# A change to a kernel

A Trainium2 kernel in raw Bass. Each change is traced through the code before it is run; then its result is given, and at the end why.

## The inputs

The reference program's inputs, by name, type and shape:

~~~text
x: float32 [16, 256, 512]
ctx_1024: float32 [16, 256, 512]
g_xattn: float32 [1]
g_ffn: float32 [1]
L0_xattn_igate_w: float32 [8, 1536]
L0_xattn_igate_b: float32 [8]
L0_xattn_fgate_w: float32 [8, 1536]
L0_xattn_fgate_b: float32 [8]
L0_xattn_ln_scale: float32 [512]
L0_ffn_router_w: float32 [16, 512]
L0_ffn_expert_gate: float32 [16, 512, 256]
L0_ffn_expert_up: float32 [16, 512, 256]
L0_ffn_expert_down: float32 [16, 256, 512]
L0_ffn_shared_gate: float32 [512, 512]
L0_ffn_shared_up: float32 [512, 512]
L0_ffn_shared_down: float32 [512, 512]
~~~

## The kernel

This version passes the check below. Parts that the changes do not touch are left out, as marked.

~~~python
from contextlib import ExitStack
import concourse.bass as bass
from concourse import mybir
F32 = mybir.dt.float32
F32R = mybir.dt.float32r
BF16 = mybir.dt.bfloat16
I32 = mybir.dt.int32
U32 = mybir.dt.uint32
ALU = mybir.AluOpType
ACT = mybir.ActivationFunctionType
AX_X = mybir.AxisListType.X
P = 128
B, S, D = 16, 256, 512
NH, DH = 8, 64
E, I = 16, 256
IS = 512
PARTS = ((0, 0), (0, 1), (1, 0))
FG = 32
TOPK = 2
T = B * S
ST = S // P
NT = T // P
DC = D // P
IC = I // P
SC = IS // P
# ... lines 26 to 31 left out
TILES = (T * TOPK + E * (P - 1)) // P
# ... lines 33 to 38 stand in the diff
    def __init__(self, sem, per=1, start=0):
        self.sem, self.per, self.start = sem, per, start
    def upto(self, n, k=None):
        value = n * self.per + (self.per if k is None else k)
        if isinstance(value, int) and value <= 0:
            return 0
        return value + self.start
class Item:
    def __init__(self, i, offset):
        self.i, self.offset = i, offset
        self.n = i * 2 + offset
        self.half = i + offset // 2
        self.par = offset % 2
    def __add__(self, k):
        return Item(self.i, self.offset + k)
def flamingo_kernel(nc, x, ctx_in, g_xattn, g_ffn, igate_w, igate_b, fgate_w, fgate_b, ln_scale,
# ... lines 55 to 57 left out
    c_tok = ctx_in.rearrange("b (j p) d -> b p j d", p=P)
# ... lines 59 to 64 stand in the diff
        def event(name, per=1, start=0):
            return Event(stack.enter_context(nc.semaphore(name)), per, start)
        bank = [stack.enter_context(nc.psum_tensor(f"bank{n}", [P, 512], F32)) for n in range(8)]
        TP, SM, MB, QK, HO, FF = bank[0], bank[1], bank[2:4], bank[4:6], bank[6], bank[7]
        GU = [FF, TP, FF, FF]
# ... lines 70 to 74 left out
        ones_b = sb("ones_b", [P, P], BF16)
# ... lines 76 to 87 left out
        tanh_g = sb("tanh_g", [P, 2])
        EW = DC * 2 * I + IC * D
        w_ring = sb("w_ring", [P, RING, 2, EW], F32R)
        w_gu = w_ring[:, :, :, 0:DC * 2 * I].rearrange("p r h (c i) -> p r h c i", c=DC)
        w_dn = w_ring[:, :, :, DC * 2 * I:EW].rearrange("p r h (c d) -> p r h c d", c=IC)
# ... lines 93 to 98 stand in the diff
        v_aug = area[1][:, 0:2 * ST * NH * VW].rearrange("p (a j h w) -> p a j h w", a=2, j=ST, h=NH)
        xn = sb("xn", [P, D])
        xnT = area[0][:, 0:2 * DC * S].rearrange("p (a c s) -> p a c s", a=2, c=DC)
        ctxT = sb("ctxT", [P, 2, DC, S])
# ... lines 103 to 126 left out
        x2_stat = sb("x2_stat", [P, ST, 6])
# ... lines 128 to 133 stand in the diff
        x2nT = sb("x2nT", [P, 2, DC, S], F32R)
        logit_row = sb("logit_row", [2 * E, S])
# ... lines 136 to 142 left out
        taken = sb("taken", [P, 2, E], BF16)
# ... lines 144 to 147 left out
        silu_t = sb("silu_t", [P, S])
        sh_act = sb("sh_act", [P, 2, S])
        sh_actT = sb("sh_actT", [P, 2, SC, S], F32R)
        base_out = sb("base_out", [P, NT, D])
# ... lines 152 to 154 left out
        all_w = sb("all_w", [P, B, ST * TOPK])
        count = sb("count", [P, E])
# ... lines 157 to 168 left out
        y_slot = sb("y_slot", [P, B * ST * TOPK], U32)
        first_tab = sb("first_tab", [1, E], I32)
# ... lines 171 to 175 left out
        act_aT = sh_actT[:, :, 0:2, :]
        stage = [area[k][:, 0:EW] for k in range(2)]
# ... lines 178 to 187 stand in the diff
        stood = event("stood")
# ... lines 189 to 229 left out
        x2lo_made = event("x2lo_made", ST)
        sh_hi_made = event("sh_hi_made", SC)
        sh_lo_made = event("sh_lo_made", SC)
        shared_hi_in = event("shared_hi_in")
        shared_in = event("shared_in")
        router_made = event("router_made")
# ... lines 236 to 243 left out
        chosen_made = event("chosen_made", 3)
        ranks_made = event("ranks_made")
        place_step = event("place_step", 3)
        slots_made = event("slots_made")
        scattered = [event(f"scattered{k}", 16 * ST * TOPK) for k in range(2)]
        sh_made = event("sh_made", SC)
        sh_tanh_made = event("sh_tanh_made", SC)
        sh_silu_made = event("sh_silu_made", SC)
        sh_act_made = event("sh_act_made", SC)
        sh_down_made = event("sh_down_made", ST)
        base_made = event("base_made", ST)
        counts_made = event("counts_made")
        table_step = event("table_step")
# ... lines 257 to 262 left out
        expert_dma = [event(f"expert_dma{k}", 48) for k in range(2)]
        expert_hi_in = event("expert_hi_in")
        expert0_hi_in = event("expert0_hi_in")
        expert_in = event("expert_in")
        xt_in = [event(f"xt_in{k}", 16) for k in range(XRING)]
        xt_turned = event("xt_turned")
# ... lines 269 to 271 left out
        gu_made = event("gu_made")
        act_tanh_made = event("act_tanh_made")
        act_silu_made = event("act_silu_made")
        act_made = event("act_made")
        act_turned = event("act_turned")
        actT_made = event("actT_made")
# ... lines 278 to 288 stand in the diff
        N_SHARED = 3
        def apart(eng):
            eng.sem_inc(stood.sem, 1)
        block = stack.enter_context(nc.Block())
        @block.sync
        def _(sp):
# ... lines 295 to 312 left out
            def load_next(b, more=True):
                sp.wait_ge(ctxT_made.sem, ctxT_made.upto(b.n - 2))
                apart(sp)
                sp.wait_ge(v_made.sem, v_made.upto(b.n - 2))
                apart(sp)
                load_ctx(b)
                if more:
                    sp.wait_ge(x_in[b.par].sem, x_in[b.par].upto(b.half))
                    apart(sp)
                    load_x(b + 2)
# ... lines 323 to 333 stand in the diff
            sp.wait_ge(pads_made.sem, pads_made.upto(0))
            with sp.Fori(0, E // 2) as e:
                row = sp.value_load(pad_tab[0:1, bass.ds(e, 1)], min_val=0, max_val=DUMP - P)
                sp.dma_start(routed_x[bass.ds(row, P), :], zeros[:, :]).then_inc(padded.sem, 16)
            sp.dma_start(routed_x[DUMP:DUMP + P, :], zeros[:, :]).then_inc(padded.sem, 16)
            sp.wait_ge(tables_made.sem, tables_made.upto(0))
            for par in range(2):
                sp.wait_ge(scattered[par].sem, scattered[par].upto(B // 2 - 1))
            sp.wait_ge(padded.sem, padded.upto(3 * E // 4))
            sp.wait_ge(padded_by_pool.sem, padded_by_pool.upto(E // 4 - 1))
            for n in range(XRING):
                load_tile(n, n)
            with sp.Fori(1, TILES // XRING) as lap:
                for k in range(XRING):
                    n = lap * XRING + k
# ... lines 349 to 361 stand in the diff
            made = [0]
# ... lines 363 to 437 left out
            def load_first(e):
                pool.wait_ge(pv_made.sem, pv_made.upto(B - 1))
                if e == 0:
                    pool.wait_ge(x2_made.sem, x2_made.upto(B - 1))
                load_expert(e, e)
# ... lines 443 to 447 left out
            def step(t, ahead=True, front=True, attend=True, route=True, rest=True):
                N, F, A, G, H = t + 2, t + 1, t, t + -1, t + -2
                if route:
                    h_stats(G)
                if route:
                    x2_stats(G)
                if rest and route:
                    scatter(H)
                if front:
                    values(F)
                if ahead:
                    stats(N)
# ... lines 460 to 465 stand in the diff
            stats(Item(0, 0))
# ... lines 467 to 471 left out
            for t in range(3, B - 3):
                step(Item(0, t))
# ... lines 474 to 485 stand in the diff
            pool.wait_ge(expert_in.sem, expert_in.upto(0))
            g.tensor_tensor(w_ring[:, 1, 1, :], stage[1], w_ring[:, 1, 0, :], ALU.subtract
                            ).then_inc(expert_in.sem, 1)
            load_expert(2, 0)
            pool.wait_ge(expert_in.sem, expert_in.upto(1))
            load_expert(3, 1)
            pool.wait_ge(tables_made.sem, tables_made.upto(0))
            def split_expert(e, k, lap):
                used = pool.value_load(first_tab[0:1, bass.ds(e - 1, 1)], min_val=0, max_val=TILES)
# ... lines 495 to 501 left out
                g.tensor_tensor(w_ring[:, k, 1, :], stage[k], w_ring[:, k, 0, :], ALU.subtract
                                ).then_inc(expert_in.sem, 1)
            with pool.Fori(1, E // 2 - 1) as lap:
                for k in range(2):
                    split_expert(lap * 2 + k, k, lap)
                    pool.wait_ge(expert_in.sem, expert_in.upto(lap * 2 + k))
                    apart(pool)
# ... lines 509 to 530 stand in the diff
            small = [
# ... lines 532 to 548 left out
            def turn_ctx(b, j):
# ... lines 550 to 552 left out
                turn_out(j, ctxT[:, b.par]).then_inc(ctxT_made.sem, 1)
            def turn_x(b, j):
                act.wait_ge(xn_turned.sem, xn_turned.upto(b.n, j + 1))
# ... lines 556 to 562 stand in the diff
                act.wait_ge(row_step.sem, row_step.upto(b.n - 1))
                s.activation(f_row[FG:, :], SM[FG:FG + NH, 0:S], ACT.Abs, bias=gate_bias[FG:FG + NH, :]
                             ).then_inc(f_abs_made.sem, 1)
            def log_gates(b):
                act.wait_ge(f_abs_made.sem, f_abs_made.upto(b.n))
                s.activation(f_row[FG:, :], f_row[FG:, :], ACT.Exp, scale=-1.0).then_inc(f_exp_made.sem, 1)
# ... lines 569 to 579 left out
            def head(b, h):
# ... lines 581 to 586 left out
                s.activation(decay[:, k, S:TRI], MB[k][:, S:TRI], ACT.Exp,
                             bias=key_log[:, b.par, 1, h:h + 1], scale=-1.0).then_inc(decay_made.sem, 1)
            def router(b):
                act.wait_ge(router_made.sem, router_made.upto(b.n))
                s.copy(logit_row[:, :], SM[0:2 * E, 0:S]).then_inc(logit_row_made.sem, 1)
            def top(b):
                act.wait_ge(gap_made.sem, gap_made.upto(b.n))
                s.activation(gap_exp[:, :], gap[:, :], ACT.Exp).then_inc(gap_exp_made.sem, 1)
# ... lines 595 to 601 stand in the diff
                s.copy(sh_actT[:, 0, m, :], sh_act[:, m % 2, :]).then_inc(sh_hi_made.sem, 1)
            def pad_rows():
                act.wait_ge(pads_made.sem, pads_made.upto(0))
                with act.Fori(E // 2, 3 * E // 4) as e:
                    row = act.value_load(pad_tab[0:1, bass.ds(e, 1)], min_val=0, max_val=DUMP - P)
                    act.dma_start(routed_x[bass.ds(row, P), :], zeros[:, :]).then_inc(padded.sem, 16)
            def piece(k):
                act.wait_ge(weights_in.sem, weights_in.upto(N_SHARED - 1))
                at = slice(k * SHARED_PIECE, (k + 1) * SHARED_PIECE)
# ... lines 611 to 616 stand in the diff
                    keep(H, 1)
                if attend:
# ... lines 619 to 649 left out
                if split:
# ... lines 651 to 657 stand in the diff
                if route:
# ... lines 659 to 666 left out
                if front:
# ... lines 668 to 692 stand in the diff
            step(Item(0, 2))
            for t in range(3, B - 3):
                step(Item(0, t))
            step(Item(0, B - 3))
# ... lines 697 to 707 stand in the diff
            def tanh_gate(t):
                act.wait_ge(gu_made.sem, gu_made.upto(t.n))
                s.activation(act_t[:, t.par, :], bank[2 + t.par][:, 0:I], ACT.Tanh, scale=0.5
                             ).then_inc(act_tanh_made.sem, 1)
            def copy_y(t):
                act.wait_ge(y_made.sem, y_made.upto(t.n))
# ... lines 714 to 733 left out
            for n in range(2, TILES - 2):
                expert_step(Item(0, n))
# ... lines 736 to 741 stand in the diff
            pe.wait_ge(pool_const.sem, FIRST_CONSTS)
# ... lines 743 to 745 left out
            for c in range(DC):
                last = tr(SM[:, (3 * DC + c) * 16:(3 * DC + c + 1) * 16],
# ... lines 748 to 750 left out
            def turn_tile(src):
                for c in range(DC):
                    last = tr(TP[:, c * P:(c + 1) * P], src[:, c * P:(c + 1) * P], ident[:, :])
# ... lines 754 to 762 left out
            def turn_ctx(b, j):
                pe.wait_ge(c_in[b.par].sem, c_in[b.par].upto(b.half))
# ... lines 765 to 771 stand in the diff
# ... lines 772 to 774 left out
            def gates_pe(b):
# ... lines 776 to 778 left out
                for c in range(2 * DC):
                    src = (xnT if c < DC else ctxT)[:, b.par, c % DC, :]
                    last = mm(SM[0:FG + NH, 0:S], gate_wT[:, c, :], src, start=(c == 0), stop=(c == 2 * DC - 1))
# ... lines 782 to 824 left out
            def rank(b, front, attend):
                pe.wait_ge(chosen_made.sem, chosen_made.upto(b.n, 2))
                if front:
                    pe.wait_ge(gates_read.sem, gates_read.upto(b.n + 3))
                elif attend:
                    pe.wait_ge(key_made.sem, key_made.upto(b.n + 2))
                mm(SM[:, 0:E], before_b[:, :], chosen[:, 0, :], start=True, stop=False)
                mm(SM[:, 0:E], ones_b[:, :], taken[:, b.par, :], start=False, stop=True)
                mm(SM[:, E:2 * E], before_b[:, :], chosen[:, 1, :], start=True, stop=False)
                mm(SM[:, E:2 * E], ones_b[:, :], taken_mid[:, :], start=False, stop=True
                   ).then_inc(ranks_made.sem, 1)
# ... lines 836 to 853 left out
            def shared(b, m):
                pe.wait_ge(shared_in.sem, shared_in.upto(SHARED_PIECES - 1))
                pe.wait_ge(x2lo_made.sem, x2lo_made.upto(b.n))
                if m == 0:
                    pe.wait_ge(base_made.sem, base_made.upto(b.n - 1))
                elif m > 1:
                    pe.wait_ge(sh_act_made.sem, sh_act_made.upto(b.n, 1 if m == 2 else 3))
                for at, w in ((0, sh_gate), (S, sh_up)):
                    for c in range(DC):
                        for p, (w_part, x_part) in enumerate(PARTS):
                            last = mm(GU[m][:, at:at + S], w[:, w_part, c, m * P:(m + 1) * P], x2nT[:, x_part, c, :],
                                      start=(c + p == 0), stop=(c == DC - 1 and p == 2))
                last.then_inc(sh_made.sem, 1)
            def shared_down(b, j):
                pe.wait_ge(sh_act_made.sem, sh_act_made.upto(b.n))
                if j:
                    pe.wait_ge(base_made.sem, base_made.upto(b.n, j))
                for m in range(SC):
                    pe.wait_ge(sh_lo_made.sem, sh_lo_made.upto(b.n, m + 1))
                    for p, (w_part, x_part) in enumerate(PARTS):
                        last = mm(FF[:, :], sh_actT[:, x_part, m, j * P:(j + 1) * P], sh_down[:, w_part, m, :],
                                  start=(m + p == 0), stop=(m == SC - 1 and p == 2))
# ... lines 876 to 885 stand in the diff
                    spread(A, 1)
                if rest:
# ... lines 888 to 916 left out
                if route:
# ... lines 918 to 924 stand in the diff
# ... lines 925 to 927 left out
                if rest:
                    shared_down(H, 1)
                if attend:
# ... lines 931 to 959 stand in the diff
            step(Item(0, 2))
# ... lines 961 to 964 left out
            step(Item(0, B - 1), front=False)
            drain(Item(0, B - 1), Item(0, B - 2))
# ... lines 967 to 973 stand in the diff
                for c in range(DC):
                    last = tr(bank[t.par][:, c * P:(c + 1) * P], xt[:, k, c * P:(c + 1) * P], ident[:, :])
                last.then_inc(xt_turned.sem, 1)
            def expert_of(t):
                return pe.value_load(expert_tab[0:1, bass.ds(t.n, 1)], min_val=0, max_val=E - 1)
            def gate_up(t, e, slot):
                pe.wait_ge(expert_in.sem, e + 1)
# ... lines 981 to 1022 left out
            for n in range(2, TILES - 2):
# ... lines 1024 to 1029 stand in the diff
            def base_tile(b, j):
                return base_out[:, bass.ds(b.n * ST + j, 1), :].rearrange("p a d -> p (a d)")
# ... lines 1032 to 1182 left out
            def top(b):
                dve.wait_ge(logits_made.sem, logits_made.upto(b.n))
                apart(dve)
                for j in range(ST):
                    v.max(top8[:, j, :], logits[:, j, :]).then_inc(top_step.sem, 1)
                for j in range(ST):
                    dve.wait_ge(top_step.sem, top_step.upto(b.n, j + 1))
                    apart(dve)
                    v.max_index(top8_at[:, j, :], top8[:, j, :], logits[:, j, :]).then_inc(top_step.sem, 1)
                v.tensor_tensor(gap[:, :], top8[:, :, 1], top8[:, :, 0], ALU.subtract
                                ).then_inc(gap_made.sem, 1)
# ... lines 1194 to 1208 left out
            def weigh(b):
                kept = all_w[:, bass.ds(b.n, 1), :].rearrange("p a (j k) -> p (a j) k", k=TOPK)
                dve.wait_ge(gap_exp_made.sem, gap_exp_made.upto(b.n))
                v.tensor_scalar(gap_den[:, :], gap_exp[:, :], 1.0, None, ALU.add).then_inc(w_step.sem, 1)
                dve.wait_ge(w_step.sem, w_step.upto(b.n, 1))
                apart(dve)
                v.reciprocal(kept[:, :, 0], gap_den[:, :]).then_inc(w_step.sem, 1)
                dve.wait_ge(w_step.sem, w_step.upto(b.n, 2))
                v.tensor_tensor(kept[:, :, 1], kept[:, :, 0], gap_exp[:, :], ALU.mult
                                ).then_inc(w_step.sem, 1)
            def rank(b):
                dve.wait_ge(ranks_made.sem, ranks_made.upto(b.n))
                v.tensor_tensor(place[:, :, :], SM[:, 0:ST * E].rearrange("p (j n) -> p j n", j=ST),
                                expert_row[:, :].unsqueeze(1).to_broadcast([P, ST, E]), ALU.add
                                ).then_inc(place_step.sem, 1)
            def slots(b):
# ... lines 1225 to 1231 left out
                v.tensor_reduce(slot_of, place_pick[:, :, :], AX_X, ALU.add).then_inc(place_step.sem, 1)
                dve.wait_ge(place_step.sem, place_step.upto(b.n, 3))
                dve.wait_ge(scattered[b.par].sem, scattered[b.par].upto(b.half - 1))
                apart(dve)
                v.tensor_copy(slot_u[:, b.par, :], slot_of).then_inc(slots_made.sem, 1)
# ... lines 1237 to 1246 stand in the diff
                apart(dve)
                v.tensor_tensor(sh_actT[:, 1, m, :], sh_act[:, m % 2, :], sh_actT[:, 0, m, :], ALU.subtract
                                ).then_inc(sh_lo_made.sem, 1)
# ... lines 1250 to 1254 left out
            def shared_down(b, j):
                dve.wait_ge(sh_down_made.sem, sh_down_made.upto(b.n, j + 1))
                v.scalar_tensor_tensor(base_tile(b, j), FF[:, :], tanh_g[:, 1:2], base_tile(b, j),
                                       ALU.mult, ALU.add
                                       ).then_inc(base_made.sem, 1)
            steps = [0]
            def then(ins):
                steps[0] += 1
# ... lines 1263 to 1271 stand in the diff
                dve.wait_ge(shared_hi_in.sem, shared_hi_in.upto(k))
                at = slice(k * SHARED_PIECE, (k + 1) * SHARED_PIECE)
                v.tensor_tensor(sh_flat[:, 1, at], sh_in[:, at], sh_flat[:, 0, at], ALU.subtract
# ... lines 1275 to 1280 stand in the diff
                    head(A, 0)
# ... lines 1282 to 1308 left out
                if rest:
                    shared(H, 3)
                if route:
# ... lines 1312 to 1318 stand in the diff
                    head(A, 5)
# ... lines 1320 to 1327 left out
                if split:
# ... lines 1329 to 1335 stand in the diff
                if ahead:
# ... lines 1337 to 1343 stand in the diff
                if route:
                    turn(G, 1)
                if front:
# ... lines 1347 to 1401 stand in the diff
            step(Item(0, 2))
# ... lines 1403 to 1425 left out
            v.tensor_copy(first_tab[:, :], tile_first[0:1, :])
# ... lines 1427 to 1433 stand in the diff
            def silu(t):
# ... lines 1435 to 1469 left out
            then(v.tensor_reduce(y_slot_f[:, :], hot_shift, AX_X, ALU.add))
# ... lines 1471 to 1509 stand in the diff
_OUTS = [((B, S, D), 'float32')]
# ... lines 1511 to 1528 left out
~~~

## The check

Each version is built for the chip and then run in the instruction-level simulator with its race detector on. The run must end, and the outputs must be finite and agree with the reference within bounds. A version can fail by a data race, a semaphore race, a deadlock, NaN or inf, wrong values, a read of memory that it has not written, or a refusal by the build. The simulator fills memory that was never written with NaN and refuses most reads of bytes that still belong to an earlier tile. The race detector takes semaphore waits and drains, with what follows from them, as order. Queue order serves between TensorE's matmuls and transposes, except in the row-tile case below; on another engine it does not order a compute instruction's write after an earlier compute instruction's read, whatever the distance. It also counts as data races, when nothing orders them, two engines on one PSUM bank and 32-partition quadrant, reads included; two matmuls from different row tiles of one tiling mode into one bank and quadrant; and two Pool instructions in which different Q7 cores both read or both write the same 16 partitions, the cores being counted from each operand's start partition. A wait on an engine's compute instruction covers its earlier compute instructions. Most reads of SBUF or PSUM bytes last written under another tensor's name are refused, padding included.

## Change 1, to the kernel above

~~~diff
--- before.py
+++ after.py
@@ -33,6 +33,9 @@
 TILES += TILES % 2
 RING = 2
 XRING = 4
+LATE = 12
+YRING = 8
+LATE_LOADS = [7, 15]
 TRI = S + P
 VW = DH + 1
 class Event:
@@ -59,6 +62,8 @@
     out_tok = out.rearrange("b s d -> (b s) d")
     routed_x = nc.dram_tensor("routed_x", (DUMP + P, D), F32).ap()
     routed_y = nc.dram_tensor("routed_y", (TILES * P, D), F32).ap()
+    kept_w = nc.dram_tensor("kept_w", (2, P, 3 * DC * IS), F32).ap()
+    kept_x = nc.dram_tensor("kept_x", (B - LATE, P, 2 * DC * S), F32).ap()
     with ExitStack() as stack:
         def sb(name, shape, dt=F32):
             return stack.enter_context(nc.sbuf_tensor(name, shape, dt))
@@ -93,6 +98,8 @@
         sh_flat = w_ring[:, :, :, :].rearrange("p r h n -> p r (h n)")
         sh_w = sh_flat.rearrange("p r (w c i) -> p r w c i", w=3, c=DC)
         sh_gate, sh_up, sh_down = (sh_w[:, :, k] for k in range(3))
+        with nc.sbuf_tensor("late_lo", [P, 2 * EW], F32R) as late_lo:
+            pass
         area = [sb("area0", [P, EW]), sb("area1", [P, 2 * ST * NH * VW + 4 * TRI])]
         assert 2 * ST * NH * VW + 4 * TRI >= EW and 2 * DC * S + ST * D == EW
         cs_in = sb("cs_in", [P, 2, ST, D])
@@ -128,6 +135,8 @@
         x2_mv = sb("x2_mv", [P, ST, 2])
         x2_var = sb("x2_var", [P, ST])
         x2_rstd = sb("x2_rstd", [P, ST])
+        with nc.sbuf_tensor("late_x2nT", [P, 2, DC, S], F32R) as late_x2nT:
+            pass
         x2n = sb("x2n", [P, 2, ST, D])
         rows = x2n[0:E].rearrange("p a j d -> p (a j) d")
         gate_rows, router_rows = rows[:, 0:3, :].rearrange("p a d -> p (a d)"), rows[:, 3, :]
@@ -178,10 +187,18 @@
         y_out = cs_in[:, 0]
         hot_shift = cs_in[:, 1].rearrange("p j (n e) -> p (j n) e", e=E)
         zeros = xn[:, :]
-        y_at = sb("y_at", [P, 4, TOPK], U32)
-        y_in = [area[k // 2][:, k % 2 * TOPK * D:(k % 2 + 1) * TOPK * D].rearrange("p (k d) -> p k d", k=TOPK)
-                for k in range(4)]
-        fin = [area[k // 2][:, (4 + k % 2) * D:(5 + k % 2) * D] for k in range(4)]
+        y_flat = [w_ring[:, 1].rearrange("p h n -> p (h n)").bitcast(F32),
+                  ctxT[:, :, :, :].rearrange("p a c s -> p (a c s)")]
+        y_in = [y_flat[k // 6][:, k % 6 * TOPK * D:(k % 6 + 1) * TOPK * D].rearrange("p (k d) -> p k d", k=TOPK)
+                for k in range(YRING)]
+        late_xT = [late_x2nT, x2nT]
+        late_x = [of[:, :, :, :].rearrange("p h c s -> p (h c s)") for of in late_xT]
+        def late_w(k, part, c):
+            if part == 0:
+                return sh_w[:, 0, k, c, :]
+            return late_lo[:, (k * DC + c) * IS:(k * DC + c + 1) * IS]
+        LGU = [bank[7], bank[2], bank[3], bank[4]]
+        LDN = [bank[5], bank[6]]
         small_in = event("small_in", 16)
         weights_in = event("weights_in", 16)
         pool_const = event("pool_const")
@@ -278,11 +295,14 @@
         y_made = event("y_made", start=1)
         y_copied = event("y_copied")
         y_stored = [event(f"y_stored{k}", 16) for k in range(2)]
-        y_at_made = event("y_at_made")
-        y_got = [event(f"y_got{k}", 16 * TOPK) for k in range(4)]
+        kept_w_out = event("kept_w_out", 16)
+        kept_w_in = event("kept_w_in", 16)
+        kept_x_out = event("kept_x_out", 16)
+        kept_x_in = [event(f"kept_x_in{k}", 16) for k in range(2)]
+        y_got = [event(f"y_got{k}", 16 * TOPK) for k in range(YRING)]
         fin_step = event("fin_step")
         fin_made = event("fin_made")
-        out_stored = [event(f"out_stored{k}", 16) for k in range(4)]
+        out_stored = event("out_stored", 16)
         SHARED_PIECES = 6
         SHARED_PIECE = 2 * EW // SHARED_PIECES
         N_SMALL = 8
@@ -323,11 +343,16 @@
             for u in range(2):
                 load_next(Item(0, 2 + u))
             sp.wait_ge(shared_in.sem, shared_in.upto(SHARED_PIECES - 1))
+            for part in range(2):
+                sp.dma_start(kept_w[part], sh_flat[:, part, :].bitcast(F32)).then_inc(kept_w_out.sem, 16)
             with sp.Fori(1, (B - 4) // 2) as i:
                 for u in range(2):
                     load_next(Item(i, 2 + u))
             for n in range(B - 2, B):
                 load_next(Item(0, n), more=False)
+            for q in range(B - LATE):
+                sp.wait_ge(x2lo_made.sem, x2lo_made.upto(LATE + q))
+                sp.dma_start(kept_x[q], late_x[1].bitcast(F32)).then_inc(kept_x_out.sem, 16)
             def load_tile(n, k):
                 row = sp.value_load(row_tab[0:1, bass.ds(n, 1)], min_val=0, max_val=DUMP)
                 sp.dma_start(xt[:, k, :], routed_x[bass.ds(row, P), :]).then_inc(xt_in[k].sem, 16)
@@ -349,13 +374,13 @@
                     sp.wait_ge(xt_turned.sem, xt_turned.upto(n - XRING))
                     apart(sp)
                     load_tile(n, k)
-            with sp.Fori(0, NT // 4) as i:
-                for k in range(4):
-                    n = i * 4 + k
+            for n in range(NT):
+                if n < NT - ST:
                     sp.wait_ge(fin_made.sem, fin_made.upto(n))
-                    sp.dma_start(out_tok[bass.ds(n * P, P), :], fin[k]).then_inc(out_stored[k].sem, 16)
-            for k in range(4):
-                sp.wait_ge(out_stored[k].sem, out_stored[k].upto(NT // 4 - 1))
+                else:
+                    sp.wait_ge(base_made.sem, base_made.upto(B - 1, n - (NT - ST) + 1))
+                sp.dma_start(out_tok[n * P:(n + 1) * P, :], base_out[:, n, :]).then_inc(out_stored.sem, 16)
+            sp.wait_ge(out_stored.sem, out_stored.upto(NT - 1))
         @block.gpsimd
         def _(pool):
             g = nc.gpsimd
@@ -460,6 +485,8 @@
             def drain(G, H):
                 h_stats(G)
                 x2_stats(G)
+                load_first(0)
+                load_first(1)
                 scatter(H)
                 scatter(G)
             other_constants()
@@ -474,12 +501,10 @@
             step(Item(0, B - 3))
             step(Item(0, B - 2), ahead=False)
             step(Item(0, B - 1), ahead=False, front=False)
-            load_first(1)
             drain(Item(0, B - 1), Item(0, B - 2))
             pad_rows()
-            load_first(0)
-            step(Item(0, B + 1), ahead=False, front=False, attend=False, route=False)
-            pool.wait_ge(sh_down_made.sem, sh_down_made.upto(B - 1))
+            pool.wait_ge(sh_down_made.sem, sh_down_made.upto(LATE - 1))
+            pool.wait_ge(kept_w_out.sem, kept_w_out.upto(1))
             pool.wait_ge(expert_dma[1].sem, expert_dma[1].upto(0))
             g.tensor_tensor(w_ring[:, 1, 0, :], stage[1], one[:, :].to_broadcast([P, EW]), ALU.mult).then_inc(expert_hi_in.sem, 1)
             pool.wait_ge(expert_hi_in.sem, expert_hi_in.upto(0))
@@ -509,22 +534,42 @@
                     load_expert(lap * 2 + k + 2, k)
             for k in range(2):
                 split_expert(E - 2 + k, k, E // 2 - 1)
+            for k in range(2):
+                pool.wait_ge(expert_in.sem, expert_in.upto(E - 2 + k))
+                pool.dma_start(late_lo[:, k * EW:(k + 1) * EW], kept_w[1][:, k * EW:(k + 1) * EW]
+                               ).then_inc(kept_w_in.sem, 16)
+            used = pool.value_load(first_tab[0:1, E - 1:E], min_val=0, max_val=TILES)
+            pool.wait_ge(y_made.sem, used + y_made.start)
+            apart(pool)
+            for k in range(3):
+                at = slice(k * DC * IS, (k + 1) * DC * IS)
+                pool.dma_start(sh_flat[:, 0, at], kept_w[0][:, at]).then_inc(kept_w_in.sem, 16)
+            def load_late(q):
+                pool.dma_start(late_x[q % 2], kept_x[q]).then_inc(kept_x_in[q % 2].sem, 16)
+            pool.wait_ge(kept_x_out.sem, kept_x_out.upto(B - LATE - 1))
+            pool.wait_ge(xt_turned.sem, xt_turned.upto(TILES - 1))
+            load_late(0)
+            pool.wait_ge(gu_made.sem, gu_made.upto(TILES - 1))
+            load_late(1)
             for par in range(2):
                 pool.wait_ge(y_stored[par].sem, y_stored[par].upto(TILES // 2 - 1))
-            def gather(n, k):
-                pool.wait_ge(y_at_made.sem, y_at_made.upto(n))
-                apart(pool)
+            pool.wait_ge(table_step.sem, TABLE_STEPS + SLOT_STEPS)
+            def gather(n):
+                k = n % YRING
+                if n >= YRING:
+                    pool.wait_ge(fin_made.sem, fin_made.upto(n - YRING))
                 for c in range(TOPK):
+                    at = n * TOPK + c
                     pool.indirect_dma_start(
                         out=y_in[k][:, c, :], in_=routed_y, out_offset=None,
-                        in_offset=bass.IndirectOffsetOnAxis(ap=y_at[:, k, c:c + 1], axis=0),
+                        in_offset=bass.IndirectOffsetOnAxis(ap=y_slot[:, at:at + 1], axis=0),
                     ).then_inc(y_got[k].sem, 16)
-            for k in range(4):
-                gather(k, k)
-            with pool.Fori(1, NT // 4) as i:
-                for k in range(4):
-                    pool.wait_ge(fin_made.sem, fin_made.upto(i * 4 + k - 4))
-                    gather(i * 4 + k, k)
+            for n in range(NT):
+                if n in LATE_LOADS:
+                    q = LATE_LOADS.index(n) + 2
+                    pool.wait_ge(sh_made.sem, sh_made.upto(LATE + q - 2))
+                    load_late(q)
+                gather(n)
         @block.scalar
         def _(act):
             s = nc.scalar
@@ -556,7 +601,11 @@
                 turn_out(j, xnT[:, b.par]).then_inc(xnT_made.sem, 1)
             def turn(b, j):
                 act.wait_ge(x2_turned.sem, x2_turned.upto(b.n, j + 1))
-                act.wait_ge(sh_made.sem, sh_made.upto(b.n - 1))
+                if b.n - 1 < LATE:
+                    act.wait_ge(sh_made.sem, sh_made.upto(b.n - 1))
+                else:
+                    act.wait_ge(router_made.sem, router_made.upto(b.n - 1))
+                    act.wait_ge(kept_x_out.sem, kept_x_out.upto(b.n - 1 - LATE))
                 turn_out(j, x2nT[:, 0]).then_inc(x2nT_made.sem, 1)
             def abs_gates(b):
                 act.wait_ge(gates_made.sem, gates_made.upto(b.n))
@@ -595,7 +644,7 @@
             def shared(b, m):
                 act.wait_ge(sh_made.sem, sh_made.upto(b.n, m + 1))
                 act.wait_ge(sh_silu_made.sem, sh_silu_made.upto(b.n, m))
-                s.activation(silu_t[:, :], GU[m][:, 0:S], ACT.Tanh, scale=0.5).then_inc(sh_tanh_made.sem, 1)
+                s.activation(silu_t[:, :], (GU if b.n < LATE else LGU)[m][:, 0:S], ACT.Tanh, scale=0.5).then_inc(sh_tanh_made.sem, 1)
             def keep(b, m):
                 act.wait_ge(sh_act_made.sem, sh_act_made.upto(b.n, m + 1))
                 act.wait_ge(sh_down_made.sem, sh_down_made.upto(b.n - 1))
@@ -611,6 +660,8 @@
                 s.copy(sh_flat[:, 0, at], sh_in[:, at]).then_inc(shared_hi_in.sem, 1)
             def step(t, front=True, attend=True, route=True, rest=True, split=False):
                 F, A, G, H = t + 1, t, t + -1, t + -2
+                inner, rest = rest, rest and H.n < LATE
+                mix = route and G.n < LATE
                 if attend:
                     head(A, 0)
                 if rest:
@@ -651,7 +702,7 @@
                     piece(5)
                 if rest:
                     keep(H, 3)
-                if rest and route:
+                if inner and route:
                     top(H)
                 if front:
                     abs_gates(F)
@@ -668,25 +719,18 @@
                     max_hi(F)
                 if route:
                     router(G)
+                if mix:
                     shared(G, 0)
                     keep(G, 0)
                     shared(G, 1)
                 if front:
                     columns(F)
             def drain(G, H):
-                keep(H, 1)
-                shared(H, 2)
-                keep(H, 2)
                 top(H)
-                shared(H, 3)
-                keep(H, 3)
                 turn(G, 0)
                 turn(G, 1)
                 router(G)
                 top(G)
-                shared(G, 0)
-                keep(G, 0)
-                shared(G, 1)
             step(Item(0, -1), attend=False, route=False, rest=False)
             step(Item(0, 0), route=False, rest=False, split=True)
             step(Item(0, 1), rest=False)
@@ -697,11 +741,12 @@
             step(Item(0, B - 2))
             step(Item(0, B - 1), front=False)
             drain(Item(0, B - 1), Item(0, B - 2))
+            act.wait_ge(expert_dma[0].sem, expert_dma[0].upto(0))
+            act.wait_ge(sh_down_made.sem, sh_down_made.upto(LATE - 1))
+            act.wait_ge(kept_w_out.sem, kept_w_out.upto(1))
+            s.copy(w_ring[:, 0, 0, :], stage[0]).then_inc(expert0_hi_in.sem, 1)
             pad_rows()
-            step(Item(0, B + 1), front=False, attend=False, route=False)
-            act.wait_ge(expert_dma[0].sem, expert_dma[0].upto(0))
-            act.wait_ge(sh_made.sem, sh_made.upto(B - 1))
-            s.copy(w_ring[:, 0, 0, :], stage[0]).then_inc(expert0_hi_in.sem, 1)
+            act.wait_ge(kept_x_out.sem, kept_x_out.upto(B - LATE - 1))
             def copy_x(t):
                 act.wait_ge(xt_turned.sem, xt_turned.upto(t.n))
                 s.copy(xtT[:, 0, t.par, :], bank[t.par][:, :]).then_inc(xtT_made.sem, 1)
@@ -736,6 +781,20 @@
             expert_step(Item(0, TILES - 2), ahead2=False)
             expert_step(Item(0, TILES - 1), ahead2=False, ahead1=False)
             store_y(Item(0, TILES - 1))
+            def late_keep(b, m):
+                if b.n == LATE and m == 0:
+                    act.wait_ge(y_made.sem, y_made.upto(TILES - 1))
+                keep(b, m)
+            for q in range(B - LATE):
+                b = Item(0, LATE + q)
+                shared(b, 0)
+                shared(b, 1)
+                late_keep(b, 0)
+                late_keep(b, 1)
+                shared(b, 2)
+                late_keep(b, 2)
+                shared(b, 3)
+                late_keep(b, 3)
         @block.tensor
         def _(pe):
             mm, tr = nc.tensor.matmul, nc.tensor.transpose
@@ -765,7 +824,8 @@
                 pe.wait_ge(ctxT_made.sem, ctxT_made.upto(b.n, j))
                 pe.wait_ge(xnT_made.sem, xnT_made.upto(b.n - 1))
                 pe.wait_ge(x2lo_made.sem, x2lo_made.upto(b.n - 3))
-                pe.wait_ge(sh_act_made.sem, sh_act_made.upto(b.n - 3, 2))
+                if b.n - 3 < LATE:
+                    pe.wait_ge(sh_act_made.sem, sh_act_made.upto(b.n - 3, 2))
                 turn_tile(cs_in[:, b.par, j, :]).then_inc(ctx_turned.sem, 1)
             def turn_x(b, j):
                 pe.wait_ge(xn_made.sem, xn_made.upto(b.n, j + 1))
@@ -876,10 +936,11 @@
                 last.then_inc(sh_down_made.sem, 1)
             def count_rows(b):
                 pe.wait_ge(chosen_made.sem, chosen_made.upto(B - 1))
-                pe.wait_ge(place_step.sem, place_step.upto(B - 1, 1))
-                mm(SM[:, 0:E], ones_b[:, :], taken[:, B % 2, :], start=True, stop=True).then_inc(counts_made.sem, 1)
+                mm(FF[:, 0:E], ones_b[:, :], taken[:, B % 2, :], start=True, stop=True).then_inc(counts_made.sem, 1)
             def step(t, front=True, attend=True, route=True, rest=True):
                 F, A, G, H = t + 1, t, t + -1, t + -2
+                inner, rest = rest, rest and H.n < LATE
+                mix = route and G.n < LATE
                 if attend:
                     scores_pair(A, 0)
                     spread(A, 0)
@@ -918,7 +979,7 @@
                     turn(G, 0, front)
                 if rest:
                     shared_down(H, 0)
-                if rest and route:
+                if inner and route:
                     rank(H, front, attend)
                 if attend:
                     pv(A, 4)
@@ -931,29 +992,25 @@
                     scores_pair(A, 3)
                 if route:
                     router(G, front)
+                if mix:
                     shared(G, 0)
                 if attend:
                     pv(A, 6)
                     pv(A, 7)
                 if route:
                     logits_pe(G)
+                if mix:
                     shared(G, 1)
                 if front:
                     columns(F, route)
             def drain(G, H):
-                shared(H, 2)
-                shared(H, 3)
+                rank(H, False, False)
                 turn(G, 0, False)
-                shared_down(H, 0)
                 turn(G, 1, False)
-                rank(H, False, False)
                 router(G, False)
-                shared_down(H, 1)
                 logits_pe(G)
                 rank(G, False, False)
                 count_rows(G)
-                shared(G, 0)
-                shared(G, 1)
             step(Item(0, -1), attend=False, route=False, rest=False)
             step(Item(0, 0), route=False, rest=False)
             step(Item(0, 1), rest=False)
@@ -967,7 +1024,6 @@
             pe.wait_ge(table_step.sem, TABLE_STEPS)
             tr(SM[0:1, 0:P], tile_info[:, 2:3], ident[:, :])
             tr(SM[0:1, P:2 * P], tile_info[:, 3:4], ident[:, :]).then_inc(tables_turned.sem, 1)
-            step(Item(0, B + 1), front=False, attend=False, route=False)
             def turn_rows(n, t, k):
                 pe.wait_ge(xt_in[k].sem, n)
                 pe.wait_ge(xt_lo_made.sem, xt_lo_made.upto(t.n - 2))
@@ -1024,6 +1080,43 @@
                 expert_step(Item(0, n), (n + 2) % XRING, (n + 2) // XRING)
             for n in range(TILES - 2, TILES):
                 expert_step(Item(0, n), 0, 0, ahead2=False, ahead1=n + 1 < TILES)
+            def late_shared(q, m):
+                b = LATE + q
+                if q == 0 and m == 0:
+                    pe.wait_ge(kept_w_in.sem, kept_w_in.upto(4))
+                    pe.wait_ge(act_made.sem, act_made.upto(TILES - 1))
+                    pe.wait_ge(actT_made.sem, actT_made.upto(TILES - 1))
+                if m == 0:
+                    pe.wait_ge(kept_x_in[q % 2].sem, kept_x_in[q % 2].upto(q // 2))
+                pe.wait_ge(sh_act_made.sem, sh_act_made.upto(b - 1, m + 1))
+                for at, w in ((0, 0), (S, 1)):
+                    for c in range(DC):
+                        for p, (w_part, x_part) in enumerate(PARTS):
+                            last = mm(LGU[m][:, at:at + S], late_w(w, w_part, c)[:, m * P:(m + 1) * P],
+                                      late_xT[q % 2][:, x_part, c, :], start=(c + p == 0), stop=(c == DC - 1 and p == 2))
+                last.then_inc(sh_made.sem, 1)
+            def late_down(q, j):
+                b = LATE + q
+                if q == 0:
+                    pe.wait_ge(y_copied.sem, y_copied.upto(TILES - 1))
+                pe.wait_ge(base_made.sem, base_made.upto(b - 1, j + 1))
+                for m in range(SC):
+                    pe.wait_ge(sh_lo_made.sem, sh_lo_made.upto(b, m + 1))
+                    for p, (w_part, x_part) in enumerate(PARTS):
+                        last = mm(LDN[j][:, :], sh_actT[:, x_part, m, j * P:(j + 1) * P], late_w(2, w_part, m),
+                                  start=(m + p == 0), stop=(m == SC - 1 and p == 2))
+                last.then_inc(sh_down_made.sem, 1)
+            for m in range(SC):
+                late_shared(0, m)
+            for q in range(1, B - LATE):
+                late_shared(q, 0)
+                late_down(q - 1, 0)
+                late_shared(q, 1)
+                late_down(q - 1, 1)
+                late_shared(q, 2)
+                late_shared(q, 3)
+            for j in range(ST):
+                late_down(B - LATE - 1, j)
         @block.vector
         def _(dve):
             v = nc.vector
@@ -1237,10 +1330,10 @@
             def shared(b, m):
                 dve.wait_ge(sh_tanh_made.sem, sh_tanh_made.upto(b.n, m + 1))
                 dve.wait_ge(sh_lo_made.sem, sh_lo_made.upto(b.n, m - 1))
-                v.scalar_tensor_tensor(sh_act[:, m % 2, :], silu_t[:, :], 1.0, GU[m][:, 0:S], ALU.add, ALU.mult
+                v.scalar_tensor_tensor(sh_act[:, m % 2, :], silu_t[:, :], 1.0, (GU if b.n < LATE else LGU)[m][:, 0:S], ALU.add, ALU.mult
                                        ).then_inc(sh_silu_made.sem, 1)
                 dve.wait_ge(sh_silu_made.sem, sh_silu_made.upto(b.n, m + 1))
-                v.scalar_tensor_tensor(sh_act[:, m % 2, :], sh_act[:, m % 2, :], 0.5, GU[m][:, S:2 * S],
+                v.scalar_tensor_tensor(sh_act[:, m % 2, :], sh_act[:, m % 2, :], 0.5, (GU if b.n < LATE else LGU)[m][:, S:2 * S],
                                        ALU.mult, ALU.mult).then_inc(sh_act_made.sem, 1)
             def keep(b, m):
                 dve.wait_ge(sh_hi_made.sem, sh_hi_made.upto(b.n, m + 1))
@@ -1263,9 +1356,8 @@
                 ins.then_inc(table_step.sem, 1)
                 dve.wait_ge(table_step.sem, steps[0])
             def count_rows(b):
-                then(v.memset(zeros, 0.0))
                 dve.wait_ge(counts_made.sem, counts_made.upto(0))
-                then(v.tensor_copy(count[:, :], SM[:, 0:E]))
+                then(v.tensor_copy(count[:, :], FF[:, 0:E]))
                 then(v.tensor_tensor(pad_f[:, :], count[:, :], expert_row[:, :], ALU.add))
                 v.tensor_copy(pad_tab[:, :], pad_f[0:1, :]).then_inc(pads_made.sem, 1)
             def piece(k):
@@ -1275,6 +1367,8 @@
                                 ).then_inc(shared_in.sem, 1)
             def step(t, ahead=True, front=True, attend=True, route=True, rest=True, split=False):
                 N, F, A, G, H = t + 2, t + 1, t, t + -1, t + -2
+                inner, rest = rest, rest and H.n < LATE
+                mix = route and G.n < LATE
                 if route:
                     h_stats(G)
                 if attend:
@@ -1312,7 +1406,7 @@
                     x2_stats(G)
                 if rest:
                     keep(H, 2)
-                if rest and route:
+                if inner and route:
                     top(H)
                 if attend:
                     head(A, 4)
@@ -1329,7 +1423,7 @@
                     piece(5)
                 if front:
                     read_gates(F)
-                if rest and route:
+                if inner and route:
                     choose(H)
                 if route:
                     turn(G, 0)
@@ -1337,7 +1431,7 @@
                     stats(N)
                 if rest:
                     shared_down(H, 0)
-                if rest and route:
+                if inner and route:
                     rank(H)
                 if attend:
                     out_pair(A, 2)
@@ -1347,55 +1441,46 @@
                     rows(F)
                 if rest:
                     shared_down(H, 1)
-                if rest and route:
+                if inner and route:
                     slots(H)
                 if attend:
                     head(A, 6)
                     head(A, 7)
                 if front:
                     rows_end(F)
-                if route:
+                if mix:
                     shared(G, 0)
+                if route:
                     keep_logits(G)
                 if attend:
                     out_pair(A, 3)
-                if route:
+                if mix:
                     keep(G, 0)
                     shared(G, 1)
                 if front:
                     columns(F)
-                if rest and route:
+                if inner and route:
                     weigh(H)
             def drain(G, H):
                 h_stats(G)
-                keep(H, 1)
-                shared(H, 2)
+                top(H)
+                choose(H)
                 center(G)
                 x2_add(G)
+                weigh(H)
+                rank(H)
                 x2_stats(G)
-                keep(H, 2)
-                top(H)
-                choose(H)
-                shared(H, 3)
+                slots(H)
+                then(v.memset(zeros, 0.0))
                 post_norm(G)
-                keep(H, 3)
                 turn(G, 0)
-                shared_down(H, 0)
                 turn(G, 1)
-                rank(H)
-                slots(H)
                 keep_logits(G)
-                shared_down(H, 1)
-                weigh(H)
                 top(G)
                 choose(G)
                 rank(G)
                 slots(G)
-                weigh(G)
                 count_rows(G)
-                shared(G, 0)
-                keep(G, 0)
-                shared(G, 1)
             step(Item(0, -1), attend=False, route=False, rest=False)
             step(Item(0, 0), route=False, rest=False, split=True)
             step(Item(0, 1), rest=False)
@@ -1427,7 +1512,7 @@
             dve.wait_ge(tables_turned.sem, tables_turned.upto(0))
             v.tensor_copy(row_tab[:, :], SM[0:1, 0:P])
             v.tensor_copy(expert_tab[:, :], SM[0:1, P:2 * P]).then_inc(tables_made.sem, 1)
-            step(Item(0, B + 1), ahead=False, front=False, attend=False, route=False)
+            weigh(Item(0, B - 1))
             dve.wait_ge(expert0_hi_in.sem, expert0_hi_in.upto(0))
             v.tensor_tensor(w_ring[:, 0, 1, :], stage[0], w_ring[:, 0, 0, :], ALU.subtract
                             ).then_inc(expert_in.sem, 1)
@@ -1471,39 +1556,69 @@
             then(v.tensor_tensor(y_slot_f[:, :], y_slot_f[:, :],
                                  all_slot[:, :, :].rearrange("p b n -> p (b n)"), ALU.add))
             then(v.tensor_copy(y_slot[:, :], y_slot_f[:, :]))
+            weights = all_w[:, :, :].rearrange("p b n -> p (b n)")
+            then(v.tensor_scalar(weights, weights, tanh_g[:, 1:2], None, ALU.mult))
+            assert steps[0] == TABLE_STEPS + SLOT_STEPS
             for n in range(2, TILES - 2):
                 expert_step(Item(0, n))
             expert_step(Item(0, TILES - 2), ahead2=False)
             expert_step(Item(0, TILES - 1), ahead2=False, ahead1=False)
-            def place_rows(n, k):
-                v.tensor_copy(y_at[:, k, :], y_slot[:, bass.ds(n * TOPK, TOPK)]).then_inc(y_at_made.sem, 1)
-            weights = all_w[:, :, :].rearrange("p b n -> p (b n)")
-            then(v.tensor_scalar(weights, weights, tanh_g[:, 1:2], None, ALU.mult))
-            def combine(lap, k, more=True):
-                n = lap * 4 + k
-                dve.wait_ge(y_got[k].sem, y_got[k].upto(lap))
-                v.scalar_tensor_tensor(y_in[k][:, 0, :], y_in[k][:, 0, :], weights[:, bass.ds(n * TOPK, 1)],
-                                       base_out[:, bass.ds(n, 1), :].rearrange("p a d -> p (a d)"),
-                                       ALU.mult, ALU.add).then_inc(fin_step.sem, 1)
+            dve.wait_ge(base_made.sem, base_made.upto(LATE - 1))
+            done = [0]
+            def combine():
+                n = done[0]
+                done[0] += 1
+                k = n % YRING
+                dve.wait_ge(y_got[k].sem, y_got[k].upto(n // YRING))
+                if LATE * ST <= n < NT - ST:
+                    dve.wait_ge(base_made.sem, base_made.upto(n // ST, n % ST + 1))
+                v.scalar_tensor_tensor(base_out[:, n, :], y_in[k][:, 0, :], weights[:, n * TOPK:n * TOPK + 1],
+                                       base_out[:, n, :], ALU.mult, ALU.add).then_inc(fin_step.sem, 1)
                 dve.wait_ge(fin_step.sem, fin_step.upto(n))
-                dve.wait_ge(out_stored[k].sem, out_stored[k].upto(lap - 1))
-                v.scalar_tensor_tensor(fin[k], y_in[k][:, 1, :], weights[:, bass.ds(n * TOPK + 1, 1)],
-                                       y_in[k][:, 0, :], ALU.mult, ALU.add).then_inc(fin_made.sem, 1)
-                if more:
-                    place_rows(n + 4, k)
-            dve.wait_ge(table_step.sem, table_step.upto(steps[0] - 1))
-            for k in range(4):
-                place_rows(k, k)
-            for k in range(4):
-                combine(0, k)
-            with dve.Fori(1, NT // 4 - 1) as i:
-                for k in range(4):
-                    combine(i, k)
-            for k in range(4):
-                combine(NT // 4 - 1, k, more=False)
+                v.scalar_tensor_tensor(base_out[:, n, :], y_in[k][:, 1, :], weights[:, n * TOPK + 1:n * TOPK + 2],
+                                       base_out[:, n, :], ALU.mult, ALU.add).then_inc(fin_made.sem, 1)
+            def late_base(q, j):
+                b = LATE + q
+                dve.wait_ge(sh_down_made.sem, sh_down_made.upto(b, j + 1))
+                if b == B - 1:
+                    dve.wait_ge(fin_made.sem, fin_made.upto(b * ST + j))
+                v.scalar_tensor_tensor(base_out[:, b * ST + j, :], LDN[j][:, :], tanh_g[:, 1:2],
+                                       base_out[:, b * ST + j, :], ALU.mult, ALU.add).then_inc(base_made.sem, 1)
+            for q in range(B - LATE):
+                b = Item(0, LATE + q)
+                shared(b, 0)
+                if q:
+                    combine()
+                    late_base(q - 1, 0)
+                    combine()
+                shared(b, 1)
+                if q:
+                    late_base(q - 1, 1)
+                keep(b, 0)
+                keep(b, 1)
+                if q:
+                    combine()
+                shared(b, 2)
+                if q:
+                    combine()
+                keep(b, 2)
+                combine()
+                if q:
+                    combine()
+                shared(b, 3)
+                combine()
+                keep(b, 3)
+                if q:
+                    combine()
+            while done[0] < NT - 1:
+                combine()
+            late_base(B - LATE - 1, 0)
+            combine()
+            late_base(B - LATE - 1, 1)
 FIRST_CONSTS = 6
 POOL_CONSTS = 24
 TABLE_STEPS = 17
+SLOT_STEPS = 7
 _INS = ['x', 'ctx_1024', 'g_xattn', 'g_ffn', 'L0_xattn_igate_w', 'L0_xattn_igate_b', 'L0_xattn_fgate_w',
         'L0_xattn_fgate_b', 'L0_xattn_ln_scale', 'L0_ffn_router_w', 'L0_ffn_expert_gate', 'L0_ffn_expert_up',
         'L0_ffn_expert_down', 'L0_ffn_shared_gate', 'L0_ffn_shared_up', 'L0_ffn_shared_down']
~~~

### Trace

1. The hunks in order.
 - Constants: LATE=12, YRING=8, LATE_LOADS.
 - DRAM: `kept_w` and `kept_x`.
 - Alias tensors `late_lo` (below area0/area1) and `late_x2nT` (below x2n).
 - `y_in` moves to w_ring slot 1 and ctxT; `fin` goes. LGU = banks 7,2,3,4; LDN = banks 5,6. New events.
 - SP: stores weights and x2nT, and stores the output from base_out.
 - Pool: earlier load_first, changed ring guards, late loads, gathers.
 - ACT, PE, DVE: shared work for b>=12 leaves step/drain and follows the experts. count_rows moves to FF. The table steps move.

2. Alias sizes. EW = 4·2·256 + 2·512 = 3072. `late_lo` is 6144 words, 24576 bytes. area0 is 12288 bytes and area1 is 2080+1536 = 3616 words, 14464 bytes, so `late_lo` is area0 plus the first EW words of area1. `late_x2nT` is 2048 words and x2n is 2·2·512 = 2048, an exact cover. Permanent space does not grow. Both aliases are filled by DMA under their own names before matmuls read them: `late_lo[:, k*EW:...]` and `late_x[q % 2]`.

3. Is a DMA from F32 into F32R legal? All such loads (`late_lo`, `sh_flat[:, 0, at]`, `late_x`) issue from `pool`, and the Trainium skill on DMA gives casts to the GpSimd path only. The SP stores use `.bitcast(F32)`, so they do not cast. Legal.

4. Saved weights. sh_flat is "p r (h n)", so part 0 is ring slot 0 and part 1 is slot 1. SP waits for shared_in piece 5, then issues two stores on kept_w_out. The waits are upto(1) = 32, the full total. ACT and Pool both wait 32 and sh_down_made(11) before overwriting slots 0 and 1. DVE's slot 0 low half follows expert0_hi_in.

5. Saved activations. SP waits x2lo_made.upto(12) = 26, then stores x2nT; DVE's low half follows ACT's high half. ACT's turn(13) waits router_made(12) and kept_x_out 16. The next store needs x2lo_made(13), which needs turn(13), so only one store is in flight. Can SP be stuck earlier? load_next(15) waits on v_made and ctxT_made of 13, both before step 14. No cycle. turn(12) still waits sh_made(11), produced in step 13 where H=11 has rest.

6. Steps 13 to 15. At t=13, G=12 gives mix False and H=11 gives rest True on all three engines. At t=14, rest is False and inner keeps top, choose, rank, slots and weigh. PE's turn_ctx would wait sh_act_made(b-3); b=15 gives 12, skipped by `if b.n - 3 < LATE`, while b=14 asks for 11, made in step 13. TP was last written by shared(11,1), and shared(11,3) waits sh_act 3. The inside of PE's `turn` is left out.

7. Drain. PE rank(14) comes first and needs chosen_made(14,2). DVE runs top(14), choose(14), then weigh(14), for which ACT's leading top(14) serves. DVE rank(14) precedes keep_logits(15). slots(15) needs scatter 13, already issued. weigh(15) is later, but gap_exp has no later writer printed. Pool's load_first(0) still waits x2_made(15) and pv_made(15). Is the ST·D part of area0 read by post_norm afterwards? Its declaration is left out; the printed guard names x2_made as its release.

8. count_rows uses FF. The old reader is DVE base of 11, earlier on DVE than chosen_made(15), which PE waits; a wait covers earlier instructions. PE waits table_step 17 before expert work. The zeros memset keeps one step, only moved, so 17 stands. The seven slot steps are asserted; some are left out.

9. Late loads. `late_lo` half k waits expert_in(14+k), hence stage k has been read. Slot 0 waits y_made ≥ used+1, which with start=1 means `used` tiles, those of experts 0..14; expert 15 sits in slot 1. kept_w_in: five DMAs, PE waits upto(4) = 80, all. kept_x_in: q=0 wants 16, q=2 wants 32, and load 2 follows sh_made(12), so increments do not mix.

10. Gathers. Slot 1 gives six buffers of 1024 words, ctxT two of 1024. y_stored for all tiles implies PE finished slot 1. Gather n waits fin_made(n-8), and y_got[k] wants 32·(n//8+1) from two DMAs gated per lap. y_slot is covered by table_step 24.

11. Possible cycle between Pool and DVE. q=0 makes combines 0,1; q=1 makes 2..9; q=2 makes 10..17; q=3 makes 18..25. Gather 7 sits behind load_late(2), which waits sh_made(12), all 52. PE makes these with shared(12,3) needing only sh_act(11), so combine 7 in q=1 is reachable. Gather 15 sits behind sh_made(13) = 56; PE's late_shared(1,3) needs sh_act(12,4), already made. Combine 15 in q=2 is reachable.

12. Late pipeline. ACT keep(13,0) waits sh_down_made(12); PE reaches late_down(0,1) after late_shared(1,1), which waits sh_act(12,2). DVE's late_base(0,1) then passes. ACT and DVE agree in order: shared 0,1, keep 0,1, shared 2, keep 2, shared 3, keep 3. LGU[m] reuse waits sh_act(b-1,m+1); LDN[j] reuse waits base_made(b-1,j+1). ACT's tanh of m=1 reads bank 2 while DVE reads bank 7, so there is no collision. The first late use waits act_made, actT_made and y_copied for TILES-1. Which banks the experts' y and turned act use is left out. sh_actT is guarded by ACT's y_made(TILES-1).

13. Output. Tiles 24..29 wait base_made first; combine 28 wants base_made(14,1) = 29, given in q=3. Tiles 30 and 31 combine first, then late_base waits fin_made(30) or (31). SP stores 30 on base_made 31 and 31 on 32, others on fin_made. The sum is the same; weights are scaled by tanh_g after weigh(15). out_stored is waited only at 512.

14. Weighing: no printed line leaves an access open. The riskiest new one is the reload of ring slot 0 while expert 15 still runs, closed by `pool.wait_ge(y_made.sem, used + y_made.start)`. Next are bank 4 in LGU and the early stage 0 load, whose deciding lines are hidden. The forecast is a pass, with a data race as the main residual.

Verdict before the run: it passes the check (chance of passing: 73 in 100).

### Result

The version passed the check. It also gave the right result on a Trainium2 chip.

## Why change 1 passed

A near version failed with a data race:

~~~text
PsumBankConflict: PSUM bank conflict (core 0): DVE READ(bank1) and the earlier PE WRITE(bank1) both use PSUM bank 1, partitions 0-31, and nothing orders them: the earlier instruction is PE instruction #3377 and engine DVE is only synchronized with PE instructions through #3376.
Prior Instruction I-8736 :  PE Matmult wait:S[chosen_made]>=48 out=[dt.float32@bank1_set+32:[[512, 128], [1, 16]]] in=[dt.bfloat16@taken_set:[[32, 128], [1, 16]], dt.bfloat16@ones_b_set:[[128, 128], [1, 128]]] start_tensor_calc=True stop_tensor_calc=True tile_size=(128, 128) tile_position=(0, 0)  update:S[counts_made]++1
[cut]
~~~

From that version to this one:

~~~diff
--- before.py
+++ after.py
@@ -937,5 +937,5 @@
             def count_rows(b):
                 pe.wait_ge(chosen_made.sem, chosen_made.upto(B - 1))
-                mm(SM[:, 2 * E:3 * E], ones_b[:, :], taken[:, B % 2, :], start=True, stop=True).then_inc(counts_made.sem, 1)
+                mm(FF[:, 0:E], ones_b[:, :], taken[:, B % 2, :], start=True, stop=True).then_inc(counts_made.sem, 1)
             def step(t, front=True, attend=True, route=True, rest=True):
                 F, A, G, H = t + 1, t, t + -1, t + -2
@@ -1358,5 +1358,5 @@
             def count_rows(b):
                 dve.wait_ge(counts_made.sem, counts_made.upto(0))
-                then(v.tensor_copy(count[:, :], SM[:, 2 * E:3 * E]))
+                then(v.tensor_copy(count[:, :], FF[:, 0:E]))
                 then(v.tensor_tensor(pad_f[:, :], count[:, :], expert_row[:, :], ALU.add))
                 v.tensor_copy(pad_tab[:, :], pad_f[0:1, :]).then_inc(pads_made.sem, 1)
~~~

The easiest place to break was `count_rows`. The change drops `pe.wait_ge(place_step.sem, place_step.upto(B - 1, 1))`, value 46, which kept the count matmul behind DVE's read of SM in `rank`.

In the near version the matmul still wrote SM, bank 1, after only `chosen_made` 48. DVE's `rank(15)` waits `ranks_made`, which covers PE only through `rank(15)`'s last matmul. PE #3377, the count matmul, can then write bank 1 while DVE reads it. The message names #3377 and says DVE is synchronized through #3376. That the read is the `tensor_tensor` into `place` is likely, since it is not named. Disjoint columns do not help: the PSUM page of the Trainium skill and the check both count conflicts by bank and quadrant.

This version keeps it right with `mm(FF[:, 0:E], ones_b[:, :], taken[:, B % 2, :], ...)`, in bank 7. The last printed FF reader before it is DVE's `shared_down(11, 1)` in step 13. DVE runs that before `choose(15)`, so PE's wait for `chosen_made` 48 covers it. ACT's FF reads are earlier in the same chain. DVE copies FF only after `counts_made`, and the printed table transposes on PE follow `table_step` 17, after that copy.

The trace in hindsight. The forecast was right. Step 8 decided it: it found FF's old reader and the `chosen_made` wait that covers it. It did not say that the `place_step` wait was removed, nor why SM would conflict with `rank(15)`'s read, which was the close risk.

Step 6 has two false statements. "b=14 asks for 11, made in step 13": the wait is `upto(11, 2)` = 46, and `shared(11, 0)` and `shared(11, 1)` run in step 12. "TP was last written by shared(11,1)": `turn_tile` writes TP later; that was only the last shared write. Step 1's "earlier load_first" is false in part: `load_first(0)` moves earlier, but `load_first(1)`, which stood before `drain`, now follows `h_stats(G)` and `x2_stats(G)` inside it.

Steps 6, 7, 8 and 12 left doubts on unprinted lines: `turn`, `post_norm`'s use of area0, some slot steps, and the experts' banks. The simulator pass settles these for the checker; the chip run shows only a right result.

To carry over. When a PE wait on a DVE step is dropped, list DVE's reads of the bank that the freed matmul writes, by bank and quadrant rather than column, and find the wait that covers the last one.
